# Rescheduling of the projection loop, weight staging and block-load slots in the fused two-layer graph-attention kernel

A Trainium2 kernel in Tile, reviewed for correctness before it was run.

## The reference

~~~python
import numpy as np
import jax
import jax.numpy as jnp
def _softmax(x, axis=-1):
    return jax.nn.softmax(x, axis=axis)
def _gelu(x):
    return jax.nn.gelu(x, approximate=True)
def _silu(x):
    return jax.nn.silu(x)
def _sigmoid(x):
    return jax.nn.sigmoid(x)
def _layernorm(x, axis=-1, eps=1e-5):
    m = jnp.mean(x, axis=axis, keepdims=True)
    v = jnp.var(x, axis=axis, keepdims=True)
    return (x - m) / jnp.sqrt(v + eps)
def _scatter_add(tgt, idx, src, axis=0):
    return tgt.at[idx].add(src)
def _segment_sum(src, seg, n):
    return jax.ops.segment_sum(src, seg, n)
kernel_name = 'mk_adj_preln_d1_adj_768_a9e594'
def setup_inputs(seed: int = 0):
    np.random.seed(seed)
    _w = jnp.asarray
    def _rec_inputs():
        import jax
        import jax.numpy as jnp
        _gk = jax.random.key(seed)
        x = -0.0004039 + 1 * jax.random.normal(jax.random.fold_in(_gk, 1), (128, 64, 768), jnp.float32)
        _a = jax.random.bernoulli(jax.random.fold_in(_gk, 2), 0.0625, (128, 64, 64))
        _a = jnp.logical_or(_a, jnp.swapaxes(_a, -1, -2))
        _a = jnp.logical_or(_a, jnp.eye(64, dtype=bool))
        _af = _a.astype(jnp.float32)
        adj = _af
        return x, adj
    x, adj = _rec_inputs()
    def _L0_gnn_setup():
        import jax, jax.numpy as jnp
        import numpy as np
        B, S, H, L = (32, 512, 768, 2)
        def _layer_norm(z, a, b, eps=0.001):
            mu = jnp.mean(z, axis=-1, keepdims=True)
            sigma = jnp.std(z, axis=-1, keepdims=True, ddof=1)
            return (z - mu) / (sigma + eps) * a + b
        key = jax.random.key(seed)
        ks = jax.random.split(key, 6)
        hidden_state = jax.random.normal(ks[0], (B, S, H), dtype=jnp.float32)
        adjacency_matrix = (jax.random.uniform(ks[1], (B, S, S)) < 0.2).astype(jnp.float32)
        W_left = 0.05 * jax.random.normal(ks[2], (L, H, H), dtype=jnp.float32)
        W_right = 0.05 * jax.random.normal(ks[3], (L, H, H), dtype=jnp.float32)
        W_lin = 0.05 * jax.random.normal(ks[4], (L, H, H), dtype=jnp.float32)
        b_lin = jnp.zeros((L, H), dtype=jnp.float32)
        ln_a = jnp.ones((L, H), dtype=jnp.float32)
        ln_b = jnp.zeros((L, H), dtype=jnp.float32)
        return {'hidden_state': hidden_state, 'adjacency_matrix': adjacency_matrix, 'W_left': W_left, 'W_right': W_right, 'W_lin': W_lin, 'b_lin': b_lin, 'ln_a': ln_a, 'ln_b': ln_b}
    _L0_gnn_all = _L0_gnn_setup()
    _L0_gnn_in = {k: v for k, v in _L0_gnn_all.items() if k in ('W_left', 'W_right', 'W_lin', 'b_lin', 'ln_a', 'ln_b', )}
    del _L0_gnn_all
    return {
        "x": x,
        "adj": adj,
        "L0_gnn_W_left": _L0_gnn_in["W_left"],
        "L0_gnn_W_right": _L0_gnn_in["W_right"],
        "L0_gnn_W_lin": _L0_gnn_in["W_lin"],
        "L0_gnn_b_lin": _L0_gnn_in["b_lin"],
        "L0_gnn_ln_a": _L0_gnn_in["ln_a"],
        "L0_gnn_ln_b": _L0_gnn_in["ln_b"],
    }
def reference(x, adj, L0_gnn_W_left, L0_gnn_W_right, L0_gnn_W_lin, L0_gnn_b_lin, L0_gnn_ln_a, L0_gnn_ln_b):
    import jax
    import jax.numpy as jnp
    def _L0_gnn_ref(hidden_state, adjacency_matrix, W_left, W_right, W_lin, b_lin, ln_a, ln_b):
        import jax, jax.numpy as jnp
        import numpy as np
        B, S, H, L = (32, 512, 768, 2)
        def _layer_norm(z, a, b, eps=0.001):
            mu = jnp.mean(z, axis=-1, keepdims=True)
            sigma = jnp.std(z, axis=-1, keepdims=True, ddof=1)
            return (z - mu) / (sigma + eps) * a + b
        temper = float(np.sqrt(H))
        adj = adjacency_matrix
        adj_tri = jnp.triu(adj, k=1)
        diag_mask = jnp.triu(adj, k=0) - adj_tri
        h = hidden_state
        for l in range(L):
            m_left = jnp.einsum('bsh,oh->bso', h, W_left[l])
            m_right = jnp.einsum('bsh,oh->bso', h, W_right[l])
            u_left = jnp.einsum('bih,bjh->bij', h, m_left) / temper
            u_right = jnp.einsum('bih,bjh->bij', h, m_right) / temper
            u = u_left * adj_tri + u_left * diag_mask + u_right * jnp.swapaxes(adj_tri, 1, 2)
            delta_exp_u = jnp.exp(u) * adj
            attention = delta_exp_u / (jnp.sum(delta_exp_u, axis=2, keepdims=True) + 1e-10)
            h_lin = jnp.einsum('bsh,oh->bso', h, W_lin[l]) + b_lin[l]
            ctx = jnp.matmul(attention, h_lin)
            h = jax.nn.relu(_layer_norm(ctx, ln_a[l], ln_b[l]))
        return h
    h = jnp.maximum(_layernorm(x, axis=-1), 0.0)
    x = x + _L0_gnn_ref(h, adj, L0_gnn_W_left, L0_gnn_W_right, L0_gnn_W_lin, L0_gnn_b_lin, L0_gnn_ln_a, L0_gnn_ln_b)
    return x
~~~

## The kernel before

This version passed the check below.

Parts that the change does not touch are left out, as marked.

~~~python
import math
from collections import deque
from contextlib import ExitStack
import concourse.bass as bass
import concourse.tile as tile
from concourse import mybir
from concourse._compat import with_exitstack
from concourse.masks import make_identity
F32 = mybir.dt.float32
I32 = mybir.dt.int32
AF = mybir.ActivationFunctionType
ALU = mybir.AluOpType
@with_exitstack
def kernel_body(
    ctx: ExitStack,
    tc: tile.TileContext,
    x: bass.AP,
    adj2: bass.AP,
    w_left: bass.AP,
    w_right: bass.AP,
    w_lin: bass.AP,
    b_lin: bass.AP,
# ... lines 23 to 25 left out
):
    nc = tc.nc
    B, S, H = x.shape
    L = w_lin.shape[0]
    P = 128
    C = H // P
    HH = H // 2
    K2 = 2
    D = K2 * P
    PAIR = P // S
    Q = 4
    T = Q * P
    TH = T // 2
    NB = B * S // T
    assert L == 2 and PAIR == 2 and C == 3 * K2 and TH == D
    EPS_IN, EPS_LN, EPS_ATT = 1e-5, 1e-3, 1e-10
    ISTEMPER = 1.0 / math.sqrt(H)
    const = ctx.enter_context(tc.tile_pool(name="const", bufs=1))
    wpool = ctx.enter_context(tc.tile_pool(name="weights", bufs=1))
    big = ctx.enter_context(tc.tile_pool(name="big", bufs=2))
    stat = ctx.enter_context(tc.tile_pool(name="stat", bufs=4))
    dram = ctx.enter_context(tc.tile_pool(name="dram", bufs=1, space=bass.MemoryType.DRAM))
    ps_st = ctx.enter_context(tc.tile_pool(name="ps_st", bufs=1, space=bass.MemoryType.PSUM))
    ctx.enter_context(tc.manual_schedule())
    NBB = T // S
    RINGS = 8
# ... lines 52 to 54 left out
    none = [None]
    def put(slot, *fs):
        plan.setdefault(slot, []).extend(fs)
    def put_all(slot, fs, step=1):
        for f in fs:
            if f is not None:
                put(slot, f)
            slot += step
        return slot
    def run(slot):
        if slot in plan:
            for f in plan.pop(slot):
# ... lines 67 to 71 left out
    SRC = {"l": w_left, "r": w_right, "n": w_lin}
    RAW = {8: (0, 1), 12: (1, 1), 9: (2, 1), 13: (2, 0), 3: (0, 2), 10: (1, 2), 11: (0, 0), 6: (1, 0), 14: (2, 2)}
    W_SUMS = ((5, "+", 8, 12), (9, "+", 9, 8), (8, "+", 8, 13), (0, "+", 5, 13), (4, "+", 3, 10),
# ... lines 75 to 77 left out
    T_SUMS = (("ta", "+", "B0", "B2"), ("u1", "-", "B3", "B2"), ("u2", "-", "u1", "B0"), ("u0", "-", "B5", "B4"),
              ("u3", "-", "B1", "u0"), ("td", "+", "B3", "B4"), ("tb", "-", "B5", "B1"), ("te", "-", "B0", "u3"),
              ("tc", "+", "B1", "u2"), ("tg", "+", "B2", "B4"), ("tf", "+", "B3", "B5"))
    ORDER = ((5, "X", "ta", "+2"), (8, "Z", "u1", "-0+2"), (0, "X", "u2", "+3"), (1, "Y", "u3", "-3"),
# ... lines 82 to 84 left out
    FIRST = {0: ("X", 5), 1: ("Z", 8), 3: ("Y", 1), 5: ("V", 6), 9: ("V", 7), 12: ("V", 13)}
    W = {}
    W_OPS = ((1, 9, "-", 5, 4), (2, 10, "-", 8, 9), (2, 11, "-", 10, 7), (4, 12, "+", 6, 7), (5, 13, "-", 2, 9),
# ... lines 88 to 91 left out
    X_OPS = ((3, 12, "-", 7, 4), (3, 13, "-", 3, 12), (5, 14, "+", 4, 5), (5, 15, "+", 7, 14), (6, 17, "+", 4, 11),
# ... lines 93 to 98 left out
    PRODUCTS = ((1, 4, 1, True, "+0"), (9, 11, 2, True, "+3+7"), (11, 4, 0, True, "-8"), (7, 13, 0, False, "-b"),
# ... lines 100 to 102 left out
                (1, 29, 1, False, "+2"), (25, 30, 2, False, "+4-5"), (24, 0, 1, True, "+8-a"), (28, 33, 2, False, "+a"),
                (23, 28, 0, False, "-9"), (27, 31, 1, False, "-9"), (13, 35, 2, True, "+3"), (3, 39, 0, True, "-7"),
                (19, 38, 2, False, "+5"), (29, 40, 0, False, "+a"), (31, 9, 1, False, "-0+1"), (30, 6, 0, False, "+6"),
                (2, 36, 2, True, "+0+5"), (4, 41, 0, False, "-5+7"))
    NP = len(PRODUCTS)
    NU = NB // 2
    LAST_X, LAST_W = {}, {}
    for i, (w, t, *_) in enumerate(PRODUCTS):
        LAST_X[t] = LAST_W[w] = i
    for i, _, _, a, b in W_OPS:
        for n in (a, b):
            LAST_W[n] = max(LAST_W.get(n, 0), i)
    for i, _, _, a, b in X_OPS:
        for n in (a, b):
            LAST_X[n] = max(LAST_X.get(n, 0), i)
    RING = [wpool.tile([P, 2, K2, D], F32, name=f"wp{i}") for i in range(RINGS)]
    ROOM = wpool.tile([P, 15 * K2 * D], F32, name="room")
    singles = [RING[(NU * NP + 1 + i) % RINGS][:, n] for i in range(RINGS) for n in range(2)]
    WS = [[dram.tile([P, 2, K2, D], F32, name=f"ws{l}_{i}") for i in range(NP)] for l in range(L)]
    def room(n, m):
        return ROOM[:, n * K2 * D:(n + m) * K2 * D]
    def paced(to, f):
        nc.vector.memset(to, 0.0)
        f()
    def raw_of(l, kind, i, j):
        v = SRC[kind][l].rearrange("(c p) o -> p c o", p=P)
        return v[:, j * K2:(j + 1) * K2, i * D:(i + 1) * D]
    def load_n(l):
        t = W[l, "n"] = [room(s, 1).rearrange("p (c d) -> p c d", c=K2) for s in range(len(ORDER))]
        return [lambda s=s, ij=ij: paced(t[s][:, 0, :1], lambda: nc.sync.dma_start(t[s], raw_of(l, "n", *ij)))
                for s, ij in RAW.items()]
    class Singles:
        def __init__(self, groups):
            self.free = [(n, k, limit, t) for n, (limit, ts) in enumerate(groups) for k, t in enumerate(ts)]
            self.held, self.age = {}, len(groups)
        def take(self, key, last):
            fit = [e for e in self.free if last <= e[2]]
            assert fit, ("no room", key, last)
            e = min(fit, key=lambda e: e[:2])
            self.free.remove(e)
            self.held[key] = e
            return e[3]
        def give(self, key):
            self.age += 1
            _, _, limit, t = self.held.pop(key)
            self.free.append((self.age, 0, limit, t))
        def __getitem__(self, key):
            return self.held[key][3]
    def weight_op(ss, kind, op, eng):
        i, o, sign, a, b = op
        t = ss.take((kind, o), LAST_W[o])
        if sign != "neg":
            added(eng, t, sign, ss[kind, a], ss[kind, b])
        else:
            eng.tensor_scalar_mul(t, ss[kind, a], -1.0)
    def dead(ss, kind, i):
        for n, last in LAST_W.items():
            if last == i:
                ss.give((kind, n))
    def keep_weight(l, ss, kind, i):
        nc.sync.dma_start(WS[l][i][:, "lr".index(kind)], ss[kind, PRODUCTS[i][0]])
    def stream(l, n):
        nc.sync.dma_start(RING[n % RINGS], WS[l][n % NP])
    def centre(l):
        t = W[l, "n"]
        for j in range(3):
            blocks = [s for s, (_, jj) in RAW.items() if jj == j]
            m = stat.tile([P, 3, K2], F32, name="wm", bufs=2)
            mean = stat.tile([P, K2], F32, name="wmm", bufs=2)
            def mean_of(m=m, mean=mean):
                nc.vector.reduce_sum(mean, m.rearrange("p n c -> p c n"), axis=mybir.AxisListType.X)
                nc.vector.tensor_scalar_mul(mean, mean, 1.0 / H)
            idle.extend(none * (4 if j == 0 else 0))
            for n, s in enumerate(blocks):
                idle.append(lambda n=n, s=s, m=m: nc.vector.reduce_sum(m[:, n], t[s], axis=mybir.AxisListType.X))
            idle.append(mean_of)
            for s in blocks:
                idle.append(lambda s=s, mean=mean: nc.vector.tensor_sub(
                    t[s], t[s], mean.unsqueeze(2).to_broadcast([P, K2, D])))
    def added(eng, o, sign, a, b):
        (eng.tensor_add if sign == "+" else eng.tensor_sub)(o, a, b)
    def sums_n(l):
        t = W[l, "n"]
        return [lambda o=o, s=s, a=a, b=b: added(nc.gpsimd, t[o], s, t[a], t[b]) for o, s, a, b in W_SUMS]
    def later(fs, apart):
        for f in fs:
            idle.extend(none * apart)
            idle.append(f)
    HT, TS = {}, {}
    cols = []
    def tokens_of(key):
        ht = HT[key]
        r = {f"B{2 * j + t}": ht[:, j * K2:(j + 1) * K2, t * TH:(t + 1) * TH] for j in range(3) for t in range(2)}
        r.update(TS.get(key, {}))
        return r
    free_ts = deque(range(12))
    held_ts = {}
    def new_ts(key):
        c = held_ts[key] = free_ts.popleft()
        return big.tile([P, K2, TH], F32, name=f"ts{c}", bufs=1)
    def free(key):
        free_ts.append(held_ts.pop(key))
    def sums_t(key, eng=nc.gpsimd):
        ts = TS[key] = {}
        def one(o, s, m, n):
# ... lines 208 to 212 left out
    def put_sums_t(key, first, step, base):
        fs = sums_t(key)
        put_all(first, fs[:5], step)
        for f, s in zip(fs[5:], (21, 22, 23, 24, 25, 27)):
            put(max(base + s, first + 5 * step), f)
    def tokens(l, U, n):
        if n >= 12:
            return TS[l, U][n]
        j, k = divmod(n, 4)
        return HT[1, l, 2 * U + k // 2][:, j * K2:(j + 1) * K2, k % 2 * TH:(k % 2 + 1) * TH]
    def token_op(l, U, op, eng):
        i, o, sign, a, b = op
        t = new_ts((l, U, o))
        added(eng, t, sign, tokens(l, U, a), tokens(l, U, b))
        TS.setdefault((l, U), {})[o] = t
    AHEAD_X = 4
    SLOTS = 4 * NP
    def put_token_ops(l, U, part):
        count = {}
        for op in X_OPS:
            n = count[op[0]] = count.get(op[0], 0) + 1
            slot = 4 * (op[0] - AHEAD_X) + n - 1
            if (slot < 0) == (part == "before"):
                put(slot + (SLOTS if slot < 0 else 0), lambda op=op: token_op(l, U, op, nc.gpsimd))
    def read(p, to, what, seen, copied=nc.scalar):
        todo = sorted(((int(what[n + 1], 16) in seen, n) for n in range(0, len(what), 2)))
        for old, n in todo:
# ... lines 240 to 248 left out
    def column(name, src):
        t = const.tile([P, C], F32, name=name)
        nc.sync.dma_start(t, src.rearrange("(c p) -> p c", p=P))
        return t
    KEPT = [[dram.tile([P, C, T], F32, name=f"h{l}_{u}") for u in range(NB)] for l in range(L)]
    ROWS = [dram.tile([NBB, S, H], F32, name=f"z_{u}") for u in range(NB)]
    ATT = [[dram.tile([P, Q, S], F32, name=f"att{l}_{u}") for u in range(NB)] for l in range(L)]
    eps_in = const.tile([P, 1], F32, name="eps_in")
    nc.gpsimd.memset(eps_in, EPS_IN)
    floor = const.tile([P, 1], F32, name="floor")
    nc.gpsimd.memset(floor, 1e-30)
    tri = const.tile([P, 2, S], F32, name="tri")
    KEEP = {}
    def constants(pool):
        KEEP["ident"] = pool.tile([P, P], F32, name="ident", bufs=1)
        make_identity(nc, KEEP["ident"])
        diff = pool.tile([P, S], I32, name="diff", bufs=1)
# ... lines 266 to 270 left out
    def mean_var(mv, halves):
        st = stat.tile([P, 2, 6], F32, name="st", bufs=2)
# ... lines 273 to 275 left out
    XR = {}
    turns = deque(range(4))
    def new_ht():
        turns.rotate(-1)
        return big.tile([P, C, T], F32, name=f"ht{turns[-1]}", bufs=1)
    def rows_tile(pool, g):
        if pool is not None:
            return pool.tile([P, 2, H], F32, name="x", bufs=2)
        return room(3 * g, 3).rearrange("p (a h) -> p a h", a=2)
    def blocks_tile(pool):
        if pool is not None:
            return pool.tile([P, H // 32, Q, 32], F32, name="xb", bufs=1)
        return room(6, 6).rearrange("p (b q j) -> p b q j", q=Q, j=32)
    def load_rows(l, u, pool=None, halves=(0, 1), own=None):
        XR.setdefault((l, u), [])
        for g in halves:
            t = rows_tile(pool, g) if own is None else own
            for a in range(4):
                i = 4 * g + a
                src = x[u * NBB + i] if l == 0 else ROWS[u][i]
                nc.sync.dma_start(t[a * 32:(a + 1) * 32], src.rearrange("(k j) h -> j k h", k=2))
            XR[l, u].extend([t[:, 0, :], t[:, 1, :]])
    def load_h(which, l, u):
        ht = HT[which, l, u] = new_ht()
        nc.sync.dma_start(ht, KEPT[l][u])
    def affine(which, l, u, step=1):
        def part(c0):
            for c in range(c0, c0 + step):
                ht = HT[which, l, u][:, c, :]
                nc.scalar.activation(ht, ht, AF.Relu, bias=cols[1][:, c:c + 1], scale=cols[0][:, c:c + 1])
        return [lambda c=c: part(c) for c in range(0, C if l else 0, step)]
    def transpose_rows(l, u, pool=None):
        xr, todo = XR[l, u], []
        def turned(xr, pool):
            xb = blocks_tile(pool)
            def store():
                to = KEPT[l][u].rearrange("(b i) c t -> i c b t", b=4)
                for a in range(4):
                    nc.sync.dma_start(to[:, :, :, a * P:(a + 1) * P],
                                      xb[a * 32:(a + 1) * 32].rearrange("i (c b) q j -> i c b (q j)", b=4))
            return [lambda q=q: nc.vector.transpose(
                xb[:, :, q, :], xr[q].rearrange("p (b j) -> p b j", j=32)) for q in range(Q)], store
        if l == 0:
            mv = stat.tile([P, Q, 2], F32, name="mv0", bufs=2)
            sd = stat.tile([P, Q], F32, name="sd0", bufs=2)
            rs = stat.tile([P, Q], F32, name="rs0", bufs=2)
            nb = stat.tile([P, Q], F32, name="nb0", bufs=2)
# ... lines 323 to 330 left out
            if u == 3:
                return stats, scale, norms, turned(xr, pool)
            for f in stats + none * (4 * (u < 4)) + [scale] + norms:
                todo.extend([f] + none * (u >= 4))
            todo.extend(none * (2 * (u < 4)))
        moved, store = turned(xr, pool)
        for f in moved:
            todo.append(f)
            todo.extend(none * (l or u >= 4))
        todo.append(store)
        return todo
    def places(pool, shapes, names):
        for n in names:
            shape, bufs = shapes[n]
            pool.tile(shape, F32, name=n, bufs=bufs)
    def pass_one(l, aside):
        with (tc.tile_pool(name=f"ps_one{l}", bufs=1, space=bass.MemoryType.PSUM) as ps,
              tc.tile_pool(name=f"one{l}", bufs=2, reuse_waits="tile") as sp):
            ADJ, CHAIN, M, SCORES = {}, {}, {}, {}
            shapes = {"m": ([P, C, NBB, 2, S], 2), "adj": ([P, Q, 2, S], 2), "wm": ([P, Q, 2, S], 2)}
            places(sp, shapes, ("m", "adj", "wm"))
            right = [ps.tile([P, 2 * TH], F32, name=f"right{n}") for n in range(2)]
            both = [ps.tile([P, 2 * TH], F32, name=f"both{n}") for n in range(2)]
            def spare(n):
                return RING[NU * NP % RINGS][:, n].rearrange("p c (q k s) -> p (c q) k s", k=2, s=S)
            def load_adj(u):
                ADJ[u] = spare(0) if u == NB - 1 else sp.tile([P, Q, 2, S], F32, name="adj")
                for h in range(PAIR):
                    nc.sync.dma_start(ADJ[u][h * S:(h + 1) * S].rearrange("p s k i -> p s (k i)"), adj_t[u, h])
                CHAIN[u] = chain(u)
            def softmax(u):
                return [lambda: next(CHAIN[u], None)] * 15
            def masked(u):
                return lambda: next(CHAIN[u])
            def scores(u, bank):
                ht, m = HT[1, l, u], M[u]
                p = SCORES[u] = bank.rearrange("p (q m) -> p q m", q=Q)
                for q in range(Q):
                    for c in range(C):
                        for h in range(PAIR):
                            b = q * PAIR + h
                            mb = m[:, c, b].rearrange("p k j -> p (k j)")
                            for e in (0, 32):
                                nc.tensor.matmul(p[h * S + e:h * S + e + 32, q, e:e + 95],
                                                 ht[:, c, b * S + e:b * S + e + 32], mb[:, e:e + 95],
                                                 start=(c == 0), stop=(c == C - 1))
            def chain(u):
                adj = ADJ[u]
                wm = spare(1) if u == NB - 1 else sp.tile([P, Q, 2, S], F32, name="wm", bufs=2)
# ... lines 380 to 396 left out
                s = stat.tile([P, Q], F32, name="s", bufs=2)
# ... lines 398 to 402 left out
                yield
                at = flat[:, :Q * S].rearrange("p (g q i) -> p g q i", g=2, q=Q)
                nc.vector.transpose(at.rearrange("p g q i -> p q g i"),
                                    v.rearrange("p q (g j) -> p q g j", g=2))
                to = ATT[l][u].rearrange("(b g j) q (h i) -> b h g j q i", b=2, g=2, h=2)
                for a in range(4):
                    for g in range(2):
                        yield
                        nc.sync.dma_start(to[a // 2, a % 2, g], at[a * 32:(a + 1) * 32, g])
            TURNS = {0: 0, 2: 1}
            HELD = {NP - 1: 1, 0: 2, 1: 3}
            sent = [RINGS - 1 if l else NP + 5]
            def project(U, weights, done):
                bank, seen, late = {}, (set(), set()), []
                for i, (w, t, at, new, what) in enumerate(PRODUCTS):
                    for k in range(2):
                        ns = S - 1 if k and U < NU - 1 else S
                        if new:
                            bank[k, at] = (right[at - 1] if k and at else
                                           ps_st.tile([P, 2 * TH], F32, name="V" if k else "XYZ"[at]))
                        p = bank[k, at][:, :NBB * ns].rearrange("p (g b s) -> p g b s", g=2, s=ns)
                        wk, tk = weights(i, k), tokens(l, U, t)
                        for g in range(2):
                            for c in range(K2):
                                nc.tensor.matmul(p[:, g], wk[:, c, g * P:(g + 1) * P],
                                                 tk[:, c, :].rearrange("p (b s) -> p b s", s=S)[:, :, :ns],
                                                 start=(new and g == c == 0), stop=(c == K2 - 1),
                                                 skip_group_check=True)
                            if g == 0:
                                run(4 * i + 2 * k)
                        late.append((k, p, ns, what))
                        if k and i in TURNS:
                            if U:
                                scores(2 * U - 2 + TURNS[i], both[TURNS[i]])
                            M[2 * U + TURNS[i]] = sp.tile([P, C, NBB, 2, S], F32, name="m", bufs=2)
                        now, late = late[::-1], []
                        for kk, pp, n, todo in now:
                            if any(2 * U + int(o, 16) % 4 // 2 not in M for o in todo[1::2]):
                                late.append((kk, pp, n, todo))
                                continue
                            read(pp, lambda o: M[2 * U + o % 4 // 2][:, o // 4 * K2:(o // 4 + 1) * K2,
                                                                     o % 2 * 4:o % 2 * 4 + 4, kk, :n], todo, seen[kk])
                        run(4 * i + 2 * k + 1)
                    for n, last in LAST_X.items():
                        if last == i and n >= 12:
                            free((l, U, n))
                    done(i)
            def streamed(U):
                def done(i):
                    while sent[0] < min(U * NP + i + RINGS - HELD.get(i, 0), NU * NP):
                        if U and i == 2 and sent[0] == U * NP + RINGS - 2:
                            nc.scalar.copy(RING[sent[0] % RINGS][:, 0, 0, :1], eps_in)
                            stream(l, sent[0])
                        else:
                            stream(l, sent[0])
                        sent[0] += 1
                return (lambda i, k: RING[(U * NP + i) % RINGS][:, k]), done
            def first():
                constants(sp)
                rows = x.rearrange("(n k h) s f -> n k (h s) f", k=Q, h=PAIR)
                ROWS8 = ((0, 0), (0, 2), (1, 1), (1, 3), (0, 1), (0, 3), (1, 0), (1, 2))
                xs = [ROOM[:, n * H:(n + 1) * H] for n in range(8)]
                pair = lambda n: [RING[n % RINGS][:, k] for k in range(2)]
                early = [s for n in range(5) for s in pair(NP + n)]
                spared = big.tile([P, 4, D], F32, name="bias", bufs=1)
                rest = [spared[:, 2 * n:2 * n + 2].rearrange("p c d -> p (c d)") for n in range(2)]
                rest.append(big.tile([P, K2, TH], F32, name="ts12", bufs=1).rearrange("p c t -> p (c t)"))
                put(SLOTS - 1, lambda: free_ts.append(12))
                ss = Singles(((20, chunks(2)), (23, chunks(3)), (25, early),
                              (NP, [s.rearrange("p (c d) -> p c d", c=K2) for s in rest]
                               + [room(n, 1).rearrange("p (c d) -> p c d", c=K2) for n in range(12, 15)]
                               + [s for n in range(5, RINGS) for s in pair(NP + n)])))
                order = (1, 5, 4, 8, 7, 6, 2, 0, 3)
                def load_x(n):
                    nc.sync.dma_start(xs[n], rows[ROWS8[n]])
                def load_raw(n):
                    for kind in "lr":
                        nc.sync.dma_start(ss.take((kind, n), LAST_W[n]), raw_of(0, kind, *divmod(n, 3)))
                def load_more():
                    load_raw(order[0])
# ... lines 483 to 494 left out
                warm = stat.tile([P, 1], F32, name="warm", bufs=1)
                nc.scalar.activation(warm, eps_in, AF.Sqrt)
                p = ps_st.tile([P, 2 * TH], F32, name="V")
                for _ in range(34):
                    nc.tensor.transpose(p[:, :P], KEEP["ident"], KEEP["ident"])
                load_more()
                mv = stat.tile([P, 8, 2], F32, name="mv8", bufs=1)
                sd, rs, nb = (stat.tile([P, 8], F32, name=n, bufs=1) for n in ("sd8", "rs8", "nb8"))
                hts = [new_ht() for _ in range(2)]
                for n in range(2):
                    HT[1, 0, n] = hts[n]
                def stats(n):
                    mean_var(mv[:, n, :], [xs[n][:, :HH], xs[n][:, HH:]])
# ... lines 508 to 514 left out
                PAIRS = {}
                def turn(n):
                    if n == 1:
                        banks = [ps_st.tile([P, 2 * TH], F32, name="Z"), right[1]]
                    elif n == 3:
                        banks = [ps_st.tile([P, 2 * TH], F32, name="X"), ps_st.tile([P, 2 * TH], F32, name="V")]
                    else:
                        banks = both
                    for m, p in enumerate(banks):
                        for c in range(3):
# ... lines 525 to 527 left out
                def settle(n):
                    blk, q = ROWS8[n]
                    for m, p in enumerate(PAIRS.pop(n)):
                        to = hts[blk][:, 3 * m:3 * m + 3].rearrange("p c (a g s) -> p g c a s", a=4, g=2)
                        to = to[:, q // 2, :, q % 2 * 2:q % 2 * 2 + 2, :]
                        (nc.vector.tensor_copy if m and n < 4 else nc.scalar.copy)(
                            to, p[:, :3 * P].rearrange("p (c a s) -> p c a s", c=3, a=2))
                def weight_ops(i, kind):
                    eng = nc.gpsimd if kind == "r" and i > 1 and i not in (12, 13) else nc.vector
                    return [lambda op=op: weight_op(ss, kind, op, eng) for op in W_OPS if op[0] == i]
                stats(0)
                stats(1)
# ... lines 540 to 557 left out
                put(1, lambda: turn(3), lambda: settle(3))
                for i in range(2, NP):
                    fs = weight_ops(i, "l") + weight_ops(i, "r")
                    put_all(max(2, 4 * (i - 1) - 3), fs)
                for n, (s0, s1, s2, s3) in {4: (3, 4, 5, 8), 5: (6, 7, 8, 12), 6: (13, 14, 15, 19),
                                            7: (15, 16, 18, 23)}.items():
                    put(s0, lambda n=n: stats(n))
                    put(s1, lambda n=n: inverse(n))
                    put(s2, lambda n=n: norm(n))
                    put(s3, lambda n=n: turn(n), lambda n=n: settle(n))
                put(3, lambda: load_rows(0, 2))
                own = sp.tile([P, 2, H], F32, name="own", bufs=1)
                put(12, lambda: load_rows(0, 3, halves=(0,), own=own))
                count = {}
                for op in X_OPS:
                    n = count[op[0]] = count.get(op[0], 0) + 1
                    put(max(4, 4 * (op[0] - 2)) + n - 1, lambda op=op: token_op(0, 0, op, nc.gpsimd))
                def done(i):
                    for kind in "lr":
                        keep_weight(0, ss, kind, i)
                        dead(ss, kind, i)
                    if i == 25:
                        for n in range(5):
                            stream(0, NP + n)
                return (lambda i, k: ss["lr"[k], PRODUCTS[i][0]]), done
            def chunks(n):
                t = big.tile([P, C, T], F32, name=f"ht{n}", bufs=1)
                return [t[:, c].rearrange("p (c d) -> p c d", c=K2) for c in range(C)]
            weights, done = first() if l == 0 else streamed(0)
            if l == 0:
                put(30, lambda: load_adj(0), lambda: load_adj(1))
                put(29, lambda: cols.extend([column("a_col", ln_a[0]), column("b_col", ln_b[0])]))
            else:
                turns[1], turns[2] = turns[2], turns[1]
                load_rows(l, 2)
                load_adj(0)
                load_adj(1)
                warm = stat.tile([P, 1], F32, name="warm", bufs=1)
                put(8, lambda: nc.scalar.activation(warm, eps_in, AF.Exp))
            for U in range(NU):
                if U:
                    weights, done = streamed(U)
                if l or U:
                    put_token_ops(l, U, "after")
                if l == 0 and U == 1:
                    for n in range(2):
                        put(20 + 6 * n, lambda n=n: nc.sync.dma_start(KEPT[0][n], HT[1, 0, n]))
                if U + 1 < NU:
                    def block(n, slot):
                        u = 2 * U + 2 + n
                        if (l, u) == (0, 3):
                            stats, scale, norms, (moved, store) = transpose_rows(l, u)
                            for fs, at in ((stats[:2], (57, 60)), (stats[2:], (66, 68)), ([scale], (72,)),
                                           (norms, (74, 75, 76, 77)), (moved, (79, 81, 82, 83))):
                                for f, s in zip(fs, at):
                                    put(s, f)
                            put(87, store)
                            put(SLOTS - 4, lambda: load_rows(l, 4))
                            put(101, lambda: load_h(1, l, u))
                            return
                        *todo, store = transpose_rows(l, u)
                        slot = put_all(slot, todo)
                        put(slot + 6, store)
                        if u + 1 < NB:
                            put(slot + 7, lambda: load_rows(l, u + 1, halves=(1,) if (l, u) == (0, 2) else (0, 1)))
                        slot = max(slot + 15, 92) if U == 0 and l == 0 else slot + 15
                        put(slot, lambda: load_h(1, l, u))
                        if l:
                            put_all(slot + 20, affine(1, l, u))
                    if l:
                        starts = (6 if U else 20, 48)
                    else:
                        starts = (8, 52) if U else (26, 56)
                    for n, slot in enumerate(starts):
                        put(slot - 1, lambda n=n, slot=slot: block(n, slot))
                    if U:
                        for n in range(2):
                            steps = softmax(2 * U - 2 + n)
                            slot = put_all(20 + 40 * n if l else (34, 76)[n], steps[:6], 2)
                            slot = put_all(slot, steps[6:] + [lambda n=n: load_adj(2 * U + n)])
                            put(slot + 11, masked(2 * U + n))
                    else:
                        for n in range(2):
                            put((40 if l else 106) + 2 * n, masked(n))
                    put_token_ops(l, U + 1, "before")
                else:
                    for n in range(2):
                        put(12 + 28 * n, lambda n=n: load_h(2, l, n))
                        put_all(38 + 28 * n, affine(2, l, n))
                    for n in range(2):
                        steps = softmax(2 * U - 2 + n)
                        put_all(put_all(14 + 28 * n, steps[:6], 2), steps[6:])
                    put(40, lambda: load_adj(2 * U))
                    put(54, masked(2 * U))
                    put(SLOTS - 24, lambda: load_adj(2 * U + 1))
                    put(SLOTS - 10, masked(2 * U + 1))
                    put_sums_t((2, l, 0), 94, 2, 85)
                if U in aside:
                    aside[U]()
                project(U, weights, done)
                assert not plan, sorted(plan)
            for f in list(idle):
                if f:
                    f()
            idle.clear()
            AHEAD.append(fresh(l, 0, (0, 1)))
            scores(NB - 2, both[0])
            scores(NB - 1, ps_st.tile([P, 2 * TH], F32, name="Z"))
            one, two = softmax(NB - 2), softmax(NB - 1)
            for f in one[:4] + two[:2] + one[4:]:
                f()
            put_all(3, two[2:])
    rows = {}
    def row(name, src, n0, n1, to):
        rows[name] = to
        nc.sync.dma_start(to, bass.AP(tensor=src.tensor, offset=src.offset + n0, ap=[[0, P], [1, n1 - n0]]))
    def bias(l):
        t = big.tile([P, 4, D], F32, name="bias", bufs=1)
        later([lambda i=i, to=to: paced(t[:, to, :1], lambda: row(f"b{i}", b_lin[l], i * D, (i + 1) * D, t[:, to]))
               for i, to in enumerate((1, 2, 0))], 3)
        bm = stat.tile([P, 3], F32, name="bm", bufs=1)
        bs = stat.tile([P, 1], F32, name="bs", bufs=1)
# ... lines 680 to 692 left out
    AHEAD = []
    PRELOAD = {0: 0, 3: 1, 5: 2, 9: 3}
    def fresh(l, i, rs):
        bank = ps_st.tile([P, 2 * TH], F32, name=FIRST[i][0])
        b = bank.rearrange("p (r d) -> p r d", r=2)[:, :len(rs)]
        if i in PRELOAD:
            nc.scalar.copy(b, rows["bias", l][:, PRELOAD[i]].unsqueeze(1).to_broadcast([P, len(rs), D]))
        return b
    def pass_two(l, aside):
        last = l == L - 1
        with (tc.tile_pool(name=f"ps_two{l}", bufs=1, space=bass.MemoryType.PSUM) as ps,
              tc.tile_pool(name=f"two{l}", bufs=2, reuse_waits="tile") as sp):
            def aux(n):
                return ps.tile([P, 2, T], F32, name=f"aux{n}")
            if last:
                for name, src in (("a", ln_a), ("b", ln_b)):
                    row(name, src[l], 0, H, sp.tile([P, H], F32, name=name, bufs=1))
            else:
                places(sp, {"hl": ([P, Q, H], 2), "at": ([P, Q, S], 2), "x": ([P, 2, H], 2),
                            "xb": ([P, H // 32, Q, 32], 1), "z": ([P, H], 4)}, ("hl", "at", "x", "xb", "z"))
            AT, HL = {}, {}
            def load_at(u):
                AT[u] = sp.tile([P, Q, S], F32, name="at", bufs=2)
                nc.sync.dma_start(AT[u], ATT[l][u])
            def context(u, r):
                hl, at = HL[u], AT[u]
                lo, hi = slice(0, S), slice(S, P)
                cx = [aux(n) for n in range(2)]
# ... lines 721 to 727 left out
            def context_block(u):
# ... lines 729 to 731 left out
                x, y = (ps_st.tile([P, 2 * TH], F32, name=n) for n in "XY")
# ... lines 733 to 744 left out
            XS = {}
            def last_block(u):
                rest = new_ht().rearrange("p c t -> p (c t)")
                rows["-b"] = sp.tile([P, H], F32, name="nb", bufs=1)
# ... lines 749 to 757 left out
                def offset():
                    t = stat.tile([P, 1], F32, name="hold", bufs=1)
# ... lines 760 to 763 left out
            def finish_last(u, r):
                cx = context(u, r)
                zs = [sp.tile([P, H], F32, name="z", bufs=4) for _ in range(2)]
                squares = sp.tile([P, Q, H], F32, name="hl", bufs=2)
                two = "p (n d) -> p n d"
                xs = XS[u, r]
                of = stat.tile([P, 2, 2], F32, name="of", bufs=1)
# ... lines 771 to 784 left out
            def residual(u, r):
                XS[u, r] = [sp.tile([P, H], F32, name="xr", bufs=4) for _ in range(2)]
# ... lines 787 to 789 left out
            def finish_block(u, more):
                parts = context_block(u)
                tiles = ((0, 0), (0, 1), (1, 0), (1, 1))
                zs = {t: sp.tile([P, H], F32, name="z", bufs=4) for t in tiles}
# ... lines 794 to 799 left out
                ss = stat.tile([P, Q, 2], F32, name="ssb", bufs=2)
                sd = stat.tile([P, Q], F32, name="sdb", bufs=2)
                rs = stat.tile([P, Q], F32, name="rsb", bufs=2)
# ... lines 803 to 827 left out
            def finish(u, r):
                cx = context(u, r)
                zs = [sp.tile([P, H], F32, name="z", bufs=4) for _ in range(2)]
# ... lines 831 to 833 left out
                ss = stat.tile([P, 2], F32, name="ss", bufs=2)
                sd = stat.tile([P, 2], F32, name="sd1", bufs=2)
                rs = stat.tile([P, 2], F32, name="rs1", bufs=2)
# ... lines 837 to 864 left out
            def linear(u, rs, base, ends, more):
                b, w = tokens_of((2, l, u)), W[l, "n"]
                if rs[0] == 0:
                    HL[u] = sp.tile([P, Q, H], F32, name="hl", bufs=2)
# ... lines 869 to 980 left out
def kernel(x, adj, L0_gnn_W_left, L0_gnn_W_right, L0_gnn_W_lin, L0_gnn_b_lin, L0_gnn_ln_a, L0_gnn_ln_b):
# ... lines 982 to 997 left out
    for name, a in given.items():
        arrays[f"in_{name}_dram"] = a = np.ascontiguousarray(a)
        args.append(nc.dram_tensor(f"in_{name}_dram", a.shape, mybir.dt.from_np(a.dtype), kind="ExternalInput").ap())
    args.append(nc.dram_tensor("out_0_dram", x.shape, F32, kind="ExternalOutput").ap())
# ... lines 1002 to 1006 left out
~~~

## The change

The change trims stalls in the first pass. `project` becomes one flat list of (product, half) steps, so that layer 1 can begin with two left-half products before the right-half banks come free. In the last unit only bank V still gets all 64 columns per block; the other right-half banks use the 63 that the scores need. Two ring pairs are released for streaming at product 23 instead of 25, one kind of negation moves to the Scalar engine, and several loads, stores and softmax steps get new slots.

~~~diff
--- before.py
+++ after.py
@@ -152,8 +152,10 @@
         i, o, sign, a, b = op
         t = ss.take((kind, o), LAST_W[o])
         if sign != "neg":
             added(eng, t, sign, ss[kind, a], ss[kind, b])
+        elif eng is nc.vector:
+            nc.scalar.mul(t, ss[kind, a], -1.0)
         else:
             eng.tensor_scalar_mul(t, ss[kind, a], -1.0)
     def dead(ss, kind, i):
         for n, last in LAST_W.items():
@@ -335,9 +337,9 @@
             todo.extend(none * (2 * (u < 4)))
         moved, store = turned(xr, pool)
         for f in moved:
             todo.append(f)
-            todo.extend(none * (l or u >= 4))
+            todo.extend(none)
         todo.append(store)
         return todo
     def places(pool, shapes, names):
         for n in names:
@@ -413,40 +415,45 @@
             HELD = {NP - 1: 1, 0: 2, 1: 3}
             sent = [RINGS - 1 if l else NP + 5]
             def project(U, weights, done):
                 bank, seen, late = {}, (set(), set()), []
-                for i, (w, t, at, new, what) in enumerate(PRODUCTS):
-                    for k in range(2):
-                        ns = S - 1 if k and U < NU - 1 else S
-                        if new:
-                            bank[k, at] = (right[at - 1] if k and at else
-                                           ps_st.tile([P, 2 * TH], F32, name="V" if k else "XYZ"[at]))
-                        p = bank[k, at][:, :NBB * ns].rearrange("p (g b s) -> p g b s", g=2, s=ns)
-                        wk, tk = weights(i, k), tokens(l, U, t)
-                        for g in range(2):
-                            for c in range(K2):
-                                nc.tensor.matmul(p[:, g], wk[:, c, g * P:(g + 1) * P],
-                                                 tk[:, c, :].rearrange("p (b s) -> p b s", s=S)[:, :, :ns],
-                                                 start=(new and g == c == 0), stop=(c == K2 - 1),
-                                                 skip_group_check=True)
-                            if g == 0:
-                                run(4 * i + 2 * k)
-                        late.append((k, p, ns, what))
-                        if k and i in TURNS:
-                            if U:
-                                scores(2 * U - 2 + TURNS[i], both[TURNS[i]])
-                            M[2 * U + TURNS[i]] = sp.tile([P, C, NBB, 2, S], F32, name="m", bufs=2)
-                        now, late = late[::-1], []
-                        for kk, pp, n, todo in now:
-                            if any(2 * U + int(o, 16) % 4 // 2 not in M for o in todo[1::2]):
-                                late.append((kk, pp, n, todo))
-                                continue
-                            read(pp, lambda o: M[2 * U + o % 4 // 2][:, o // 4 * K2:(o // 4 + 1) * K2,
-                                                                     o % 2 * 4:o % 2 * 4 + 4, kk, :n], todo, seen[kk])
-                        run(4 * i + 2 * k + 1)
-                    for n, last in LAST_X.items():
-                        if last == i and n >= 12:
-                            free((l, U, n))
+                steps = [(i, k) for i in range(NP) for k in range(2)]
+                if l and not U:
+                    steps[1], steps[2] = steps[2], steps[1]
+                for n, (i, k) in enumerate(steps):
+                    w, t, at, new, what = PRODUCTS[i]
+                    ns = S - 1 if k and (at or U < NU - 1) else S
+                    if new:
+                        bank[k, at] = (right[at - 1] if k and at else
+                                       ps_st.tile([P, 2 * TH], F32, name="V" if k else "XYZ"[at]))
+                    p = bank[k, at][:, :NBB * ns].rearrange("p (g b s) -> p g b s", g=2, s=ns)
+                    wk, tk = weights(i, k), tokens(l, U, t)
+                    for g in range(2):
+                        for c in range(K2):
+                            nc.tensor.matmul(p[:, g], wk[:, c, g * P:(g + 1) * P],
+                                             tk[:, c, :].rearrange("p (b s) -> p b s", s=S)[:, :, :ns],
+                                             start=(new and g == c == 0), stop=(c == K2 - 1),
+                                             skip_group_check=True)
+                        if g == 0:
+                            run(2 * n)
+                    late.append((k, p, ns, what))
+                    if k and i in TURNS:
+                        if U:
+                            scores(2 * U - 2 + TURNS[i], both[TURNS[i]])
+                        M[2 * U + TURNS[i]] = sp.tile([P, C, NBB, 2, S], F32, name="m", bufs=2)
+                    now, late = late[::-1], []
+                    for kk, pp, size, todo in now:
+                        if any(2 * U + int(o, 16) % 4 // 2 not in M for o in todo[1::2]):
+                            late.append((kk, pp, size, todo))
+                            continue
+                        read(pp, lambda o: M[2 * U + o % 4 // 2][:, o // 4 * K2:(o // 4 + 1) * K2,
+                                                                 o % 2 * 4:o % 2 * 4 + 4, kk, :size], todo, seen[kk])
+                    run(2 * n + 1)
+                    if not k:
+                        continue
+                    for o, last in LAST_X.items():
+                        if last == i and o >= 12:
+                            free((l, U, o))
                     done(i)
             def streamed(U):
                 def done(i):
                     while sent[0] < min(U * NP + i + RINGS - HELD.get(i, 0), NU * NP):
@@ -467,9 +474,9 @@
                 spared = big.tile([P, 4, D], F32, name="bias", bufs=1)
                 rest = [spared[:, 2 * n:2 * n + 2].rearrange("p c d -> p (c d)") for n in range(2)]
                 rest.append(big.tile([P, K2, TH], F32, name="ts12", bufs=1).rearrange("p c t -> p (c t)"))
                 put(SLOTS - 1, lambda: free_ts.append(12))
-                ss = Singles(((20, chunks(2)), (23, chunks(3)), (25, early),
+                ss = Singles(((20, chunks(2)), (23, chunks(3) + early[:4]), (25, early[4:]),
                               (NP, [s.rearrange("p (c d) -> p c d", c=K2) for s in rest]
                                + [room(n, 1).rearrange("p (c d) -> p c d", c=K2) for n in range(12, 15)]
                                + [s for n in range(5, RINGS) for s in pair(NP + n)])))
                 order = (1, 5, 4, 8, 7, 6, 2, 0, 3)
@@ -575,11 +582,10 @@
                 def done(i):
                     for kind in "lr":
                         keep_weight(0, ss, kind, i)
                         dead(ss, kind, i)
-                    if i == 25:
-                        for n in range(5):
-                            stream(0, NP + n)
+                    for n in {23: (0, 1), 25: (2, 3, 4)}.get(i, ()):
+                        stream(0, NP + n)
                 return (lambda i, k: ss["lr"[k], PRODUCTS[i][0]]), done
             def chunks(n):
                 t = big.tile([P, C, T], F32, name=f"ht{n}", bufs=1)
                 return [t[:, c].rearrange("p (c d) -> p c d", c=K2) for c in range(C)]
@@ -599,10 +605,11 @@
                     weights, done = streamed(U)
                 if l or U:
                     put_token_ops(l, U, "after")
                 if l == 0 and U == 1:
+                    put(12, lambda: load_rows(l, 4))
                     for n in range(2):
-                        put(20 + 6 * n, lambda n=n: nc.sync.dma_start(KEPT[0][n], HT[1, 0, n]))
+                        put(26 + 8 * n, lambda n=n: nc.sync.dma_start(KEPT[0][n], HT[1, 0, n]))
                 if U + 1 < NU:
                     def block(n, slot):
                         u = 2 * U + 2 + n
                         if (l, u) == (0, 3):
@@ -611,24 +618,23 @@
                                            (norms, (74, 75, 76, 77)), (moved, (79, 81, 82, 83))):
                                 for f, s in zip(fs, at):
                                     put(s, f)
                             put(87, store)
-                            put(SLOTS - 4, lambda: load_rows(l, 4))
-                            put(101, lambda: load_h(1, l, u))
+                            put(98, lambda: load_h(1, l, u))
                             return
                         *todo, store = transpose_rows(l, u)
                         slot = put_all(slot, todo)
                         put(slot + 6, store)
                         if u + 1 < NB:
                             put(slot + 7, lambda: load_rows(l, u + 1, halves=(1,) if (l, u) == (0, 2) else (0, 1)))
-                        slot = max(slot + 15, 92) if U == 0 and l == 0 else slot + 15
+                        slot = max(slot + 15, 85) if U == 0 and l == 0 else slot + 15
                         put(slot, lambda: load_h(1, l, u))
                         if l:
                             put_all(slot + 20, affine(1, l, u))
                     if l:
                         starts = (6 if U else 20, 48)
                     else:
-                        starts = (8, 52) if U else (26, 56)
+                        starts = ((26, 56), (18, 60))[U] if U < 2 else (8, 52)
                     for n, slot in enumerate(starts):
                         put(slot - 1, lambda n=n, slot=slot: block(n, slot))
                     if U:
                         for n in range(2):
@@ -665,9 +671,9 @@
             scores(NB - 1, ps_st.tile([P, 2 * TH], F32, name="Z"))
             one, two = softmax(NB - 2), softmax(NB - 1)
             for f in one[:4] + two[:2] + one[4:]:
                 f()
-            put_all(3, two[2:])
+            put_all(put_all(6, two[2:4], 3), two[4:])
     rows = {}
     def row(name, src, n0, n1, to):
         rows[name] = to
         nc.sync.dma_start(to, bass.AP(tensor=src.tensor, offset=src.offset + n0, ap=[[0, P], [1, n1 - n0]]))
~~~

## The check

The check is the build for the chip, then a run in the instruction-level simulator with its race detector on. The run must end, and the outputs must be finite and agree with the reference within bounds. The ways it can end:

A. it passes
B. a data race: two accesses to the same memory (SBUF, PSUM or DRAM) that nothing orders, a PSUM bank conflict among them
C. a semaphore race: a wait that different increments can meet, or an increment or clear that is not ordered with a wait and can change what the wait sees
D. deadlock or hang: instructions wait on each other for ever, whether the build finds the cycle, the simulator stops, or the run times out
E. NaN or inf turns up in an output or on the way
F. wrong values: finite, but they differ from the reference by more than the check allows
G. a read of memory that was never written or still holds another tile's data, or an access out of bounds
H. the build refuses the kernel: no space, an operand or instruction that the hardware rules do not allow, or a check of the builder such as low-precision accumulation
I. the chip stops the program with an error

## The review, before the run

**Column count per product (least trusted).** The line is now `ns = S - 1 if k and (at or U < NU - 1) else S`. In the last unit (U = 7, since NB = 16 and NU = 8), right-half products with `at == 0` use 64 columns and those with `at` 1 or 2 use 63. Before, the count was uniform within a unit: 63 everywhere for k = 1 in U < 7, and 64 everywhere in U = 7.

The count also sets the destination width, through `M[...][..., kk, :size]`. Several products from different banks feed one destination block. The first copies into it, and later ones, once the block is in `seen`, have to read it and add or subtract.

Block 7 in the last unit:
- Product 1 is `(9, 11, 2, True, "+3+7")`, so `at` = 2. It is held in `late` until `M[2U+1]` exists at product 2, then makes the first write to block 7, in columns 0..62 of half 1.
- `(3, 39, 0, True, "-7")` has `at` = 0, so `size` = 64. It updates columns 0..63 of the same block. In the lines shown, column 63 of the new `m` tile has no writer before this read.
- The last product, `(4, 41, 0, False, "-5+7")`, does the same again.

This touches 128 × 2 × 4 elements of M[15]. Units 0 to 6 never write column 63 either. In layer 0 the bytes were, as far as is shown, never written. In layer 1 the same pool space held pass-two tiles such as `hl`.

`scores` reads `mb[:, e:e+95]`, at most column 126, so the bad column 127 cannot reach an output. On values alone it would be harmless, but the read itself is invalid.

**Why V keeps 64.** `fresh` preloads bias into X, Y and V by a Scalar copy, and later matmuls appear to accumulate onto it. The Trainium skill's PSUM page says Scalar writes do not set the written bits, so an earlier matmul must cover all 512 columns. X and Y (k = 0) and V do. The `right` banks are not preloaded by `fresh`, so 504 columns are enough on the PSUM side. The fault is on the SBUF side.

**Flattened loop.** `run(2 * n)` and `run(2 * n + 1)` equal the old slots `4*i + 2*k` and `+1`. `free` and `done` fire only after k = 1. The swap in layer 1, unit 0 gives (0,0), (1,0), (0,1), (1,1). It uses banks Y, Z, right[0], right[1], each opened with `new`. `M` is created at (0,1), before either half of product 0 is read out. Safe.

**Ring and Singles.** `early[:4]` now has limit 23, and `stream(0, NP)` and `stream(0, NP + 1)` follow `dead` at product 23. `take` enforces `last <= e[2]`. The remaining risk is `assert fit`, because `W_OPS` is partly hidden.

**HT reuse.** `chunks(2)` ends at product 20 (slot 83) and its `load_h` is at 85. `chunks(3)` ends at product 23 (slot 95, taking NP = 29) and its `load_h` is at 98. Safe.

**Block slots.** For u = 2 the todo list grows from 19 to 23. Its store moves to slot 55 and the second-half load for u = 3 to slot 56, one slot after `block(1, 56)` runs at 55. At that moment `XR[0, 3]` holds two entries. The visible closures index `xr[q]` lazily, and the later statistics run at 66 and 68. Safe if the hidden `stats` and `norms` are lazy too.

**Unit 1.** Rows of u = 4 load at slot 12, before its block at 17. Starts (18, 60) finish at slot 101, below `SLOTS`. Safe.

**Softmax tail.** Steps move from 3..15 to 6..22. This is safe if the first two steps have drained Z and RING[0] is not reused before slot 22. The pass-two lines that decide this are hidden.

**Negation.** `nc.scalar.mul(t, ..., -1.0)` gives the same value and keeps its dependencies.

Chances: A 12%, B 3%, C 1%, D 4%, E 15%, F 3%, G 56%, H 5%, I 1%.

Forecast: G

## The result

The version read memory that it had not written, or went out of bounds.

~~~text
RuntimeError: Attempt to read data for sbuf tensor m_5841 (id: 447) accessed memory that's partially uninitialized
~~~

## The repair

A later version passed the same check. Against the failing version:

~~~diff
--- before.py
+++ after.py
@@ -415,19 +415,19 @@
             HELD = {NP - 1: 1, 0: 2, 1: 3}
             sent = [RINGS - 1 if l else NP + 5]
             def project(U, weights, done):
                 bank, seen, late = {}, (set(), set()), []
                 steps = [(i, k) for i in range(NP) for k in range(2)]
                 if l and not U:
                     steps[1], steps[2] = steps[2], steps[1]
                 for n, (i, k) in enumerate(steps):
                     w, t, at, new, what = PRODUCTS[i]
-                    ns = S - 1 if k and (at or U < NU - 1) else S
+                    ns = S - 1 if k and U < NU - 1 else S
                     if new:
                         bank[k, at] = (right[at - 1] if k and at else
                                        ps_st.tile([P, 2 * TH], F32, name="V" if k else "XYZ"[at]))
                     p = bank[k, at][:, :NBB * ns].rearrange("p (g b s) -> p g b s", g=2, s=ns)
                     wk, tk = weights(i, k), tokens(l, U, t)
                     for g in range(2):
                         for c in range(K2):
                             nc.tensor.matmul(p[:, g], wk[:, c, g * P:(g + 1) * P],
                                              tk[:, c, :].rearrange("p (b s) -> p b s", s=S)[:, :, :ns],
~~~

## Why

The fault is in `project`, in one line:

`ns = S - 1 if k and (at or U < NU - 1) else S`

S is 64, NB is 16 and NU is 8, so the last unit is U = 7. In units 0 to 6 every right-half product (k = 1) uses 63 columns. In unit 7 the new line gives 64 when `at` is 0 and 63 when `at` is 1 or 2. The old line gave 64 to all of them there.

`ns` is more than a matmul width. It travels through `late` as `size` and cuts the destination in `M[...][..., kk, :size]`. One destination block collects products from several banks, and `seen` tells the first contribution from the later ones. Most of the body of `read` is left out; its interface and the tool message fit a copy for the first contribution and an in-place add or subtract for the others.

Block 7 shows the clash:

1. Product 1 is `(9, 11, 2, True, "+3+7")`. Block 7 belongs to `M[2U + 1]`, since 7 % 4 // 2 is 1. That tile is made at product 2, k = 1, because of `TURNS = {0: 0, 2: 1}`, so product 1 waits in `late` until then.
2. Products 0 and 2 name only blocks 0 and 8, so product 1 is the first writer of block 7. In unit 7, for k = 1, it has `at` = 2 and writes columns 0 to 62.
3. `(3, 39, 0, True, "-7")` comes later with `at` = 0, so its slice is 64 wide. Its in-place update reads columns 0 to 63, and in the lines shown nothing has written column 63.

By those lines, 63 of the 64 columns in that access are valid. That matches "accessed memory that's partially uninitialized" on a tensor named from `m`. Earlier units also stop at column 62 for k = 1.

`scores` is not the reader that failed. It takes `mb[:, e:e + 95]` with e of 0 or 32, so it ends at flat column 126, while the missing column is 127.

The repair restores `ns = S - 1 if k and U < NU - 1 else S`. In unit 7 the k = 1 matmuls of each product now together fill all 8 × 64 columns of their bank. The first copy therefore writes column 63 from written PSUM before any update reads it. Within each unit, all read-outs into one half of a block again use the same width. This cures the read rather than hiding it. It gives up the shorter matmuls on the two `right` banks in the last unit.

Nothing else differs between the two versions. The flattened loop, the step swap in layer 1, the ring release at product 23, the Scalar negation and the moved slots all remain in the version that passed. They have nothing to do with this failure.

The evidence does not settle which access tripped first. Three lines of `PRODUCTS` are left out, and an `at` = 0 product there could meet another block first written by a 63-column product. Other pairs of that kind would fail by the same arithmetic. The message also does not say which layer it came from.

## On a chip

Probably no harm to the result: the bad value stays in flat column 127 of the affected blocks, and `scores`, the only reader of `M` shown outside the read-out itself, stops at column 126. This rests on the code shown, with most of the body of `read` left out; nothing shown says that a chip objects to reading unwritten SBUF.

## The review in hindsight

The review was right, and the deciding step was to follow `ns` past the matmul: "The count also sets the destination width, through `M[...][..., kk, :size]`." It then paired a 63-column first writer, product 1, with a 64-column updater, `(3, 39, 0, True, "-7")`, and found column 63 without a writer in the lines shown. It also showed through `mb[:, e:e+95]` that the values would survive, which spoke against F; the run itself stopped at the read, before any comparison.

One side remark outran the code. The sentence that in layer 1 "the same pool space held pass-two tiles such as `hl`" has no address behind it, and "taking NP = 29" is a count that cannot be checked while lines of `PRODUCTS` are left out. It did not carry the forecast.

## What to carry to other kernels

When a width that was uniform becomes dependent on the bank or the product, list every destination that collects from more than one of them, and compare the width of the first writer with the widths of all later read-modify-writes. An in-place add reads its whole destination slice, so a first copy that is one column short, where nothing else has written that column, makes a read of unwritten memory, even where no later consumer uses that column. Trace a width variable to every slice it cuts, not only to the matmul it was meant to shorten.
